# Ordering of the tensor engine's early maxima-row product for the first unit of the layer-3 attention against the vector engine's group statistics of pair 1

A Trainium2 kernel in raw Bass, reviewed for correctness before it was run.

## The reference

~~~python
import numpy as np
import jax
import jax.numpy as jnp
def _softmax(x, axis=-1):
    return jax.nn.softmax(x, axis=axis)
def _gelu(x):
    return jax.nn.gelu(x, approximate=True)
def _silu(x):
    return jax.nn.silu(x)
def _sigmoid(x):
    return jax.nn.sigmoid(x)
def _layernorm(x, axis=-1, eps=1e-05):
    m = jnp.mean(x, axis=axis, keepdims=True)
    v = jnp.var(x, axis=axis, keepdims=True)
    return (x - m) / jnp.sqrt(v + eps)
def _scatter_add(tgt, idx, src, axis=0):
    return tgt.at[idx].add(src)
def _segment_sum(src, seg, n):
    return jax.ops.segment_sum(src, seg, n)
kernel_name = 'mk_conv_seq_d4_conv_nchw256_r4_36d872'
def setup_inputs(seed: int=0):
    np.random.seed(seed)
    _w = jnp.asarray
    def _rec_inputs():
        import jax
        import jax.numpy as jnp
        _gk = jax.random.key(seed)
        x = -0.0002928 + 1 * jax.random.normal(jax.random.fold_in(_gk, 1), (4, 64, 16, 16), jnp.float32)
        return x
    x = _rec_inputs()
    def _L0_conv_setup():
        import jax, jax.numpy as jnp
        import numpy as np
        B, C, HID, H, W = (4, 64, 32, 16, 16)
        key = jax.random.key(seed)
        ks = jax.random.split(key, 7)
        x = jax.random.normal(ks[0], (B, C, H, W), dtype=jnp.float32)
        Wq = jax.random.normal(ks[1], (HID, C), dtype=jnp.float32) * 0.02
        bq = jax.random.normal(ks[2], (HID,), dtype=jnp.float32) * 0.02
        Wk = jax.random.normal(ks[3], (HID, C), dtype=jnp.float32) * 0.02
        bk = jax.random.normal(ks[4], (HID,), dtype=jnp.float32) * 0.02
        Wv = jax.random.normal(ks[5], (C, C), dtype=jnp.float32) * 0.02
        bv = jax.random.normal(ks[6], (C,), dtype=jnp.float32) * 0.02
        return {'x': x, 'Wq': Wq, 'bq': bq, 'Wk': Wk, 'bk': bk, 'Wv': Wv, 'bv': bv}
    _L0_conv_all = _L0_conv_setup()
    _L0_conv_in = {k: v for k, v in _L0_conv_all.items() if k in ('Wq', 'bq', 'Wk', 'bk', 'Wv', 'bv')}
    del _L0_conv_all
    def _L1_conv_setup():
        import jax, jax.numpy as jnp
        import numpy as np
        key = jax.random.key(seed)
        ks = jax.random.split(key, 8)
        B, C, W, H = (4, 64, 16, 16)
        Ck = C // 8
        x = jax.random.normal(ks[0], (B, C, W, H), dtype=jnp.float32)
        sf = (6.0 / (C + Ck)) ** 0.5
        sh = (6.0 / (C + C)) ** 0.5
        Wf = jax.random.uniform(ks[1], (Ck, C), jnp.float32, -sf, sf)
        Wg = jax.random.uniform(ks[2], (Ck, C), jnp.float32, -sf, sf)
        Wh = jax.random.uniform(ks[3], (C, C), jnp.float32, -sh, sh)
        bf = jnp.zeros((Ck,), jnp.float32)
        bg = jnp.zeros((Ck,), jnp.float32)
        bh = jnp.zeros((C,), jnp.float32)
        gamma = jax.random.uniform(ks[4], (1,), jnp.float32) * 0.5
        return {'x': x, 'Wf': Wf, 'bf': bf, 'Wg': Wg, 'bg': bg, 'Wh': Wh, 'bh': bh, 'gamma': gamma}
    _L1_conv_all = _L1_conv_setup()
    _L1_conv_in = {k: v for k, v in _L1_conv_all.items() if k in ('Wf', 'bf', 'Wg', 'bg', 'Wh', 'bh', 'gamma')}
    del _L1_conv_all
    def _L2_conv_setup():
        import jax, jax.numpy as jnp
        import numpy as np
        key = jax.random.key(seed)
        kx, kq, kk, kv = jax.random.split(key, 4)
        B, C, H, W = (4, 64, 16, 16)
        scale = 1.0 / np.sqrt(C)
        return {'x': jax.random.normal(kx, (B, C, H, W), dtype=jnp.float32), 'Wq': jax.random.normal(kq, (C, C), dtype=jnp.float32) * scale, 'Wk': jax.random.normal(kk, (C, C), dtype=jnp.float32) * scale, 'Wv': jax.random.normal(kv, (C, C), dtype=jnp.float32) * scale, 'gamma': jnp.ones((1,), dtype=jnp.float32) * 0.1}
    _L2_conv_all = _L2_conv_setup()
    _L2_conv_in = {k: v for k, v in _L2_conv_all.items() if k in ('Wq', 'Wk', 'Wv', 'gamma')}
    del _L2_conv_all
    def _L3_conv_setup():
        import jax, jax.numpy as jnp
        import numpy as np
        CHANNELS = 64
        HEADS = 8
        GROUPS = 32
        EPS = 1e-05
        key = jax.random.key(seed)
        ks = jax.random.split(key, 9)
        c = CHANNELS
        s = 1.0 / np.sqrt(c)
        return {'x': jax.random.normal(ks[0], (2, c, 16, 16), dtype=jnp.float32), 'gn_w': jnp.ones((c,), jnp.float32), 'gn_b': jnp.zeros((c,), jnp.float32), 'qkv_w': jax.random.normal(ks[1], (3 * c, c), jnp.float32) * s, 'qkv_b': jnp.zeros((3 * c,), jnp.float32), 'proj_w': jax.random.normal(ks[2], (c, c), jnp.float32) * s, 'proj_b': jnp.zeros((c,), jnp.float32), 'gproj_w': jax.random.normal(ks[3], (c, c), jnp.float32) * s, 'gproj_b': jnp.zeros((c,), jnp.float32)}
    _L3_conv_all = _L3_conv_setup()
    _L3_conv_in = {k: v for k, v in _L3_conv_all.items() if k in ('gn_w', 'gn_b', 'qkv_w', 'qkv_b', 'proj_w', 'proj_b', 'gproj_w', 'gproj_b')}
    del _L3_conv_all
    return {'x': x, 'L0_conv_Wq': _L0_conv_in['Wq'], 'L0_conv_bq': _L0_conv_in['bq'], 'L0_conv_Wk': _L0_conv_in['Wk'], 'L0_conv_bk': _L0_conv_in['bk'], 'L0_conv_Wv': _L0_conv_in['Wv'], 'L0_conv_bv': _L0_conv_in['bv'], 'L1_conv_Wf': _L1_conv_in['Wf'], 'L1_conv_bf': _L1_conv_in['bf'], 'L1_conv_Wg': _L1_conv_in['Wg'], 'L1_conv_bg': _L1_conv_in['bg'], 'L1_conv_Wh': _L1_conv_in['Wh'], 'L1_conv_bh': _L1_conv_in['bh'], 'L1_conv_gamma': _L1_conv_in['gamma'], 'L2_conv_Wq': _L2_conv_in['Wq'], 'L2_conv_Wk': _L2_conv_in['Wk'], 'L2_conv_Wv': _L2_conv_in['Wv'], 'L2_conv_gamma': _L2_conv_in['gamma'], 'L3_conv_gn_w': _L3_conv_in['gn_w'], 'L3_conv_gn_b': _L3_conv_in['gn_b'], 'L3_conv_qkv_w': _L3_conv_in['qkv_w'], 'L3_conv_qkv_b': _L3_conv_in['qkv_b'], 'L3_conv_proj_w': _L3_conv_in['proj_w'], 'L3_conv_proj_b': _L3_conv_in['proj_b'], 'L3_conv_gproj_w': _L3_conv_in['gproj_w'], 'L3_conv_gproj_b': _L3_conv_in['gproj_b']}
def reference(x, L0_conv_Wq, L0_conv_bq, L0_conv_Wk, L0_conv_bk, L0_conv_Wv, L0_conv_bv, L1_conv_Wf, L1_conv_bf, L1_conv_Wg, L1_conv_bg, L1_conv_Wh, L1_conv_bh, L1_conv_gamma, L2_conv_Wq, L2_conv_Wk, L2_conv_Wv, L2_conv_gamma, L3_conv_gn_w, L3_conv_gn_b, L3_conv_qkv_w, L3_conv_qkv_b, L3_conv_proj_w, L3_conv_proj_b, L3_conv_gproj_w, L3_conv_gproj_b):
    import jax
    import jax.numpy as jnp
    def _L0_conv_ref(x, Wq, bq, Wk, bk, Wv, bv):
        import jax, jax.numpy as jnp
        import numpy as np
        B, C, HID, H, W = (4, 64, 32, 16, 16)
        b, c, h, w = x.shape
        n = h * w
        xf = x.reshape(b, c, n)
        q = jnp.einsum('bcn,oc->bon', xf, Wq) + bq[None, :, None]
        k = jnp.einsum('bcn,oc->bon', xf, Wk) + bk[None, :, None]
        v = jnp.einsum('bcn,oc->bon', xf, Wv) + bv[None, :, None]
        energy = jnp.einsum('bhi,bhj->bij', q, k)
        weight = jax.nn.softmax(energy, axis=-1)
        attn = jnp.einsum('bcj,bij->bci', v, weight)
        return x + attn.reshape(b, c, h, w)
    def _L1_conv_ref(x, Wf, bf, Wg, bg, Wh, bh, gamma):
        import jax, jax.numpy as jnp
        import numpy as np
        B, C, W, H = x.shape
        N = W * H
        xf = x.reshape(B, C, N)
        f = jnp.einsum('kc,bcn->bkn', Wf, xf) + bf[None, :, None]
        g = jnp.einsum('kc,bcn->bkn', Wg, xf) + bg[None, :, None]
        h = jnp.einsum('oc,bcn->bon', Wh, xf) + bh[None, :, None]
        attn = jax.nn.softmax(jnp.einsum('bki,bkj->bij', f, g), axis=-1)
        sa = jnp.einsum('bcj,bji->bci', h, attn).reshape(B, C, W, H)
        return gamma[0] * sa + x
    def _L2_conv_ref(x, Wq, Wk, Wv, gamma):
        import jax, jax.numpy as jnp
        import numpy as np
        B, C, H, W = x.shape
        N = H * W
        xt = x.reshape(B, C, N)
        q = jnp.einsum('oc,bcn->bon', Wq, xt)
        k = jnp.einsum('oc,bcn->bon', Wk, xt)
        v = jnp.einsum('oc,bcn->bon', Wv, xt)
        energy = jnp.einsum('bon,bom->bnm', q, k)
        attn = jax.nn.softmax(energy, axis=-1)
        out = jnp.einsum('bcm,bnm->bcn', v, attn).reshape(B, C, H, W)
        return gamma * out + x
    def _L3_conv_ref(x, gn_w, gn_b, qkv_w, qkv_b, proj_w, proj_b, gproj_w, gproj_b):
        import jax, jax.numpy as jnp
        import numpy as np
        CHANNELS = 64
        HEADS = 8
        GROUPS = 32
        EPS = 1e-05
        b, c, h, w = x.shape
        n = h * w
        hd = c // HEADS
        scale = hd ** (-0.5)
        xg = x.reshape(b, GROUPS, -1)
        mu = jnp.mean(xg, axis=-1, keepdims=True)
        var = jnp.mean((xg - mu) ** 2, axis=-1, keepdims=True)
        xn = ((xg - mu) * jax.lax.rsqrt(var + EPS)).reshape(b, c, h, w)
        xn = xn * gn_w[None, :, None, None] + gn_b[None, :, None, None]
        gfeat = jnp.mean(xn, axis=(2, 3))
        gfeat = gfeat @ gproj_w.T + gproj_b
        qkv = jnp.einsum('bchw,oc->bohw', xn, qkv_w) + qkv_b[None, :, None, None]
        q, k, v = (qkv[:, :c], qkv[:, c:2 * c], qkv[:, 2 * c:])
        q = q.reshape(b, HEADS, hd, n).transpose(0, 1, 3, 2)
        k = k.reshape(b, HEADS, hd, n) + gfeat.reshape(b, HEADS, hd, 1) * 0.1
        v = v.reshape(b, HEADS, hd, n).transpose(0, 1, 3, 2)
        attn = jax.nn.softmax(jnp.einsum('bhnd,bhdm->bhnm', q, k) * scale, axis=-1)
        out = jnp.einsum('bhnm,bhmd->bhnd', attn, v)
        out = out.transpose(0, 1, 3, 2).reshape(b, c, h, w)
        out = jnp.einsum('bchw,oc->bohw', out, proj_w) + proj_b[None, :, None, None]
        out = out + gfeat[:, :, None, None] * 0.1
        return out + x
    def _gn(v, G=32, eps=1e-05):
        B_, C_, H_, W_ = v.shape
        g = v.reshape(B_, G, C_ // G, H_, W_)
        m = jnp.mean(g, axis=(2, 3, 4), keepdims=True)
        s = jnp.var(g, axis=(2, 3, 4), keepdims=True)
        return ((g - m) / jnp.sqrt(s + eps)).reshape(v.shape)
    def _ln_c(v, eps=1e-06):
        m = jnp.mean(v, axis=1, keepdims=True)
        s = jnp.var(v, axis=1, keepdims=True)
        return (v - m) / jnp.sqrt(s + eps)
    def _ln_t(v, eps=1e-05):
        m = jnp.mean(v, axis=-1, keepdims=True)
        s = jnp.var(v, axis=-1, keepdims=True)
        return (v - m) / jnp.sqrt(s + eps)
    def _to_tokens(v):
        B_, C_, H_, W_ = v.shape
        return v.reshape(B_, C_, H_ * W_).transpose(0, 2, 1)
    def _from_tokens(t, like):
        B_, C_, H_, W_ = like.shape
        return t.transpose(0, 2, 1).reshape(B_, C_, H_, W_)
    x = _L0_conv_ref(x, L0_conv_Wq, L0_conv_bq, L0_conv_Wk, L0_conv_bk, L0_conv_Wv, L0_conv_bv)
    x = _L1_conv_ref(x, L1_conv_Wf, L1_conv_bf, L1_conv_Wg, L1_conv_bg, L1_conv_Wh, L1_conv_bh, L1_conv_gamma)
    x = _L2_conv_ref(x, L2_conv_Wq, L2_conv_Wk, L2_conv_Wv, L2_conv_gamma)
    x = _L3_conv_ref(x, L3_conv_gn_w, L3_conv_gn_b, L3_conv_qkv_w, L3_conv_qkv_b, L3_conv_proj_w, L3_conv_proj_b, L3_conv_gproj_w, L3_conv_gproj_b)
    return x
_drawn_inputs = setup_inputs
def setup_inputs(seed=0):
    import zlib
    import numpy as np
    out = dict(_drawn_inputs(seed))
    spreads = {'L1_conv_bf': (0.0, 0.614),
     'L1_conv_bg': (0.0, 0.8),
     'L1_conv_bh': (0.0, 0.367),
     'L3_conv_gn_w': (1.0, 0.2),
     'L3_conv_gn_b': (0.0, 0.1),
     'L3_conv_qkv_b': (0.0, 0.1),
     'L3_conv_proj_b': (0.0, 0.1),
     'L3_conv_gproj_b': (0.0, 0.8)}
    factors = {'L0_conv_Wq': 8.0,
     'L0_conv_bq': 8.0,
     'L0_conv_Wk': 8.0,
     'L0_conv_bk': 8.0,
     'L0_conv_Wv': 3.95,
     'L3_conv_gproj_w': 5.68}
    for name, (base, spread) in spreads.items():
        noise = np.random.default_rng([zlib.crc32(name.encode()), seed]).standard_normal(out[name].shape)
        drawn = base * np.exp(spread * noise) if base else spread * noise
        out[name] = jnp.asarray(drawn.astype(out[name].dtype))
    for name, factor in factors.items():
        out[name] = (out[name] * factor).astype(out[name].dtype)
    return out
~~~

## The kernel before

This version failed with a data race:

~~~text
PsumBankConflict: PSUM bank conflict (core 0): PE WRITE(PS0) and the earlier DVE READ(PS0) both use PSUM bank 2, partitions 0-31, and nothing orders them: the earlier instruction is DVE instruction #61 and engine PE is only synchronized with DVE instructions through #58. Two engines may not access one 2048-byte PSUM bank within the same 32-partition quadrant at the same time, reads included and whether or not their bytes overlap (here partitions 0-127 on DVE and 0-127 on PE): the bank is one single-ported RAM per partition and the hardware does not arbitrate. On trn2 the NEFF runs to completion and NRT reports TRAINIUM_NC_ERROR_TYPE_PSUM_COLLISION (NRT_EXEC_COMPLETED_WITH_ERR, code 1004), a colliding read can return corrupted data and a colliding Activation or DVE write is mostly dropped; measured for every pairing of a PE write, an Activation read or write and a DVE read or write in one block, clean across quadrants and across banks. Order the two with a semaphore wait, or put them on different banks. (neuron-cc's scheduler fences such pairs, in a pass concourse does not run; Tile serializes the accesses to each PSUM bank.)
[cut]
~~~

Parts that the change does not touch are left out, as marked.

~~~python
from contextlib import ExitStack
import numpy as np
import concourse.bass as bass
from concourse import mybir
B, C, N = 4, 64, 256
PAIRS = 2
P = 128
HALF = N // 2
HID0 = 32
HID1 = 8
HEADS, HD = 8, 8
GROUP = 2
KINDS3 = 3
Q_LOW = (2, 3)
K_LOW = (1, 3)
QUAD = 32
MAXROW = KINDS3 * HD
HPG = P // QUAD
HALF_QUAD = QUAD // 2
V_GROUP = HPG * QUAD + HALF_QUAD
EPS = 1e-5
VALUES0 = 4
GROUPS = [
# ... lines 24 to 29 left out
COLS = ["b0", "b1", "bv0", "gamma1", "gamma2", "bq3", "bk3", "ones_rows",
# ... lines 31 to 40 left out
def conv_attention_chain(nc: bass.Bass, x: bass.AP, pack: bass.AP, out: bass.AP):
    f32, f32r = mybir.dt.float32, mybir.dt.float32r
    ALU, ACT, AX = mybir.AluOpType, mybir.ActivationFunctionType, mybir.AxisListType
# ... lines 44 to 46 left out
    R = range(PAIRS)
    UNITS = 4 * PAIRS
    with ExitStack() as ctx:
        def sb(name, shape, dt=f32):
            return ctx.enter_context(nc.sbuf_tensor(name, shape, dt))
        def pair_sb(name, shape, dt=f32):
            return [sb(f"{name}{p}", shape, dt) for p in R]
        def pair_sem(name):
            return [ctx.enter_context(nc.semaphore(f"{name}{p}")) for p in R]
        W = sb("W", [P, width])
# ... lines 57 to 67 left out
        X = pair_sb("X", [P, N])
# ... lines 69 to 71 left out
        V = pair_sb("V", [P, 2, P])
        VS = pair_sb("VS", [P, 2, P])
        NM = [[sb(f"NM{p}{b}", [P, 2]) for b in range(2)] for p in R]
        SUM = pair_sb("SUM", [P, 2, 2])
        RS = pair_sb("RS", [P, 2, 2])
        RB = pair_sb("RB", [P, N])
        ATT = pair_sb("ATT", [P, N])
        E = [[sb(f"E{p}{b}", [P, 2, N]) for b in range(2)] for p in R]
        ET = [[sb(f"ET{p}{b}", [P, 2, N]) for b in range(2)] for p in R]
        ST6 = pair_sb("ST6", [P, 6])
        MV = pair_sb("MV", [P, 2])
        GM = pair_sb("GM", [P, 9])
        half_pow = sb("half_pow", [P, 1])
        XN = pair_sb("XN", [P, N])
        QH, QL = pair_sb("QH", [P, N], f32r), pair_sb("QL", [P, N], f32r)
        KH, KL = pair_sb("KH", [P, N], f32r), pair_sb("KL", [P, N], f32r)
        sel = {k: sb(f"sel_{k}", [P, 2, HEADS, QUAD], f32r) for k in ("qh", "ql", "kh", "kl")}
        QKS = [sb(f"QKS{i}", [P, 2, N], f32r) for i in range(4)]
        QSA = [sb(f"QSA{i}", [P, N], f32r) for i in range(2)]
        NM3 = [sb(f"NM3{i}", [P, 2, HPG]) for i in range(2)]
        AUGW = [sb(f"AUGW{i}", [P, 2, P], f32r) for i in range(2)]
        E3 = [sb(f"E3{i}", [P, HPG, 2, N]) for i in range(3)]
        VA = pair_sb("VA", [P, 2 * 2 * 2, V_GROUP])
        OS = [sb(f"OS{i}", [P, 2, N]) for i in range(2)]
        R3 = [sb(f"R3{i}", [P, 4, HPG]) for i in range(2)]
        ON = sb("ON", [P, 2, 2, C])
        OT = sb("OT", [P, N])
        TB = [sb(f"TB{i}", [P, N]) for i in range(2)]
        RB3 = [sb(f"RB3{i}", [P, 2 * N // QUAD]) for i in range(2)]
        OB = [sb(f"OB{i}", [P, N]) for i in range(2)]
        Y = pair_sb("Y", [P, N])
        PS = [ctx.enter_context(nc.psum_tensor(f"PS{p}", [P, 2048], f32)) for p in R]
# ... lines 104 to 118 left out
        w_loaded = [ctx.enter_context(nc.semaphore(f"w_loaded{g}")) for g in range(len(GROUPS))]
        prep_vector = ctx.enter_context(nc.semaphore("prep_vector"))
        ones_set = ctx.enter_context(nc.semaphore("ones_set"))
        idle_set = ctx.enter_context(nc.semaphore("idle_set"))
        prep_pool = ctx.enter_context(nc.semaphore("prep_pool"))
        q_made, k_made, v_made = pair_sem("q_made"), pair_sem("k_made"), pair_sem("v_made")
        q_out, k_out, v_out = pair_sem("q_out"), pair_sem("k_out"), pair_sem("v_out")
        a2_made = ctx.enter_context(nc.semaphore("a2_made"))
        a2_out = ctx.enter_context(nc.semaphore("a2_out"))
# ... lines 128 to 137 left out
        x_new = pair_sem("x_new")
        stat = pair_sem("stat")
        group_mean, rstd, xn_out, gfeat_made = (pair_sem(n) for n in
                                                ("group_mean", "rstd", "xn_out", "gfeat_made"))
        q_high, q_low, k_high, k_low = (pair_sem(n) for n in ("q_high", "q_low", "k_high", "k_low"))
        stacked, stack_out, scores3, maxima3, max_high, max_parts = (
            ctx.enter_context(nc.semaphore(n)) for n in
            ("stacked", "stack_out", "scores3", "maxima3", "max_high", "max_parts"))
        aug_made, aug_out, scores_t, exps3, mixed3 = (
            ctx.enter_context(nc.semaphore(n)) for n in
            ("aug_made", "aug_out", "scores_t", "exps3", "mixed3"))
        o_out, turned3, recips3, on_out = (
            ctx.enter_context(nc.semaphore(n))
            for n in ("o_out", "turned3", "recips3", "on_out"))
        blocks_turned, block_recips, blocks_divided, rows_back = (
            ctx.enter_context(nc.semaphore(n))
            for n in ("blocks_turned", "block_recips", "blocks_divided", "rows_back"))
        second_norm = ctx.enter_context(nc.semaphore("second_norm"))
        first_high, first_parts, first_rows, first_out = (
            ctx.enter_context(nc.semaphore(n)) for n in
            ("first_high", "first_parts", "first_rows", "first_out"))
        out_bias_made = ctx.enter_context(nc.semaphore("out_bias_made"))
        back_made, ot_out = (ctx.enter_context(nc.semaphore(n)) for n in ("back_made", "ot_out"))
# ... lines 161 to 193 left out
        ZEROED = 2 * PAIRS + len(sel) + 1
        PREPARED = ZEROED + PAIRS + 1 + 2 * KINDS3
        @block.gpsimd
        def _(pool):
# ... lines 198 to 216 left out
            def group_rstd(p):
                pool.wait_ge(stat[p], (5, 6)[p])
                pool.tensor_tensor(GM[p][:, 3:4], GM[p][:, 2:3], half_pow[:, :], ALU.pow)\
                    .then_inc(rstd[p], 1)
# ... lines 221 to 228 left out
            def parts_of_maxima(u):
                heads = slice(2, HPG) if u == 0 else slice(0, HPG)
                rows, maxima_u = rows_of_maxima(u)[:, :, heads], NM3[u % 2][:, :, heads]
                pool.wait_ge(maxima3, 2 * u + 2)
                if u >= 2:
                    pool.wait_ge(aug_made, u - 1)
                pool.tensor_copy(rows[:, :, :, MAXROW], maxima_u).then_inc(max_high, 1)
                pool.wait_ge(max_high, u + 1)
                pool.tensor_tensor(rows[:, :, :, MAXROW + 1], maxima_u,
                                   rows[:, :, :, MAXROW].bitcast(f32), ALU.subtract)\
                    .then_inc(max_parts, 1)
            def second_factors():
                m = GM[1]
                pool.wait_ge(rstd[1], 1)
                pool.tensor_tensor(m[:, 4:5], m[:, 3:4], col("gn_w"), ALU.mult)\
                    .then_inc(second_norm, 1)
                pool.wait_ge(second_norm, 1)
                pool.tensor_scalar(m[:, 5:6], m[:, 8:9], m[:, 4:5], col("gn_b"), ALU.mult,
                                   ALU.subtract).then_inc(second_norm, 1)
            def second_normalised():
                m = GM[1]
                pool.wait_ge(second_norm, 2)
                pool.tensor_scalar(m[:, 6:7], MV[1][:, 0:1], m[:, 4:5], m[:, 5:6], ALU.mult,
                                   ALU.subtract).then_inc(second_norm, 1)
                pool.tensor_scalar(XN[1][:, :], X[1][:, :], m[:, 4:5], m[:, 5:6], ALU.mult,
                                   ALU.subtract).then_inc(xn_out[1], 1)
            group_rstd(0)
            parts_of_first()
            group_rstd(1)
            second_factors()
            parts_of_maxima(0)
            second_normalised()
            for u in range(1, UNITS):
                parts_of_maxima(u)
        @block.tensor
        def _(pe):
            def keep_clock(n, bank):
                for _ in range(n):
                    pe.matmul(bank[:, 0:N], idle[:, 0:P], idle[:, :], start=True, stop=True)
            def idle_rows():
                for r, bank in ((2, bank_d[0]), (3, bank_d[1])):
                    rows = slice(r * QUAD, (r + 1) * QUAD)
                    pe.matmul(bank[:, 0:N], idle[rows, 0:P].bitcast(f32),
                              idle[rows, :].bitcast(f32), start=True, stop=True)
            def halves(t, rows, half):
                return t[rows, half * HALF:(half + 1) * HALF]
            def values(layer, tokens, p):
                if layer == 0:
                    pe.wait_ge(w_loaded[VALUES0], 16)
                bank = v3_bank if layer == 3 else bank_c[p][:, 0:N]
                if layer == 3 and p == 1:
                    pe.wait_ge(stat[1], 8)
                    pe.wait_ge(aug_out, 2)
                for half in range(2):
                    mm = pe.matmul(bank[:, half * P:(half + 1) * P],
                                   tokens[:, half * HALF:(half + 1) * HALF], w(f"wv{layer}"),
                                   start=True, stop=True)
                mm.then_inc(v_made[p], 1)
            def values1(p):
                if p == 0:
                    pe.wait_ge(ones_set, 1)
                for half in range(2):
                    to = bank_c[p][:, N + half * P:N + (half + 1) * P]
                    pe.matmul(to, one_rows[:, :], w("vb1"), start=True, stop=False)
                    mm = pe.matmul(to, X[p][:, half * HALF:(half + 1) * HALF], w("wv1"),
                                   start=False, stop=True)
                mm.then_inc(v_made[p], 1)
            def spread_reciprocals(layer, p):
                pe.wait_ge(recips[p], layer + 1)
                if layer == 0 and p == 1:
                    pe.wait_ge(rows_out[0], 1)
                elif layer == 2:
                    pe.wait_ge(rows_out[1 - p], 1 + p)
                for half in range(2):
                    at = p * N + half * HALF
                    for b in range(2):
                        mm = pe.matmul(bank_d[1][b * C:(b + 1) * C, at:at + HALF],
                                       RS[p][:, b, half:half + 1].broadcast_to([P, C]),
                                       ident, start=True, stop=True)
                mm.then_inc(rows_made[p], 1)
            def project(layer, p):
                if layer == 0:
                    pe.wait_ge(x_loaded[p], 16)
                    if p == 0:
                        pe.wait_ge(w_loaded[0], 16)
                else:
                    if p == 0:
                        pe.wait_ge(w_loaded[layer], 16)
                    pe.wait_ge(x_new[p], layer)
                if layer == 2 and p == 0:
                    pe.wait_ge(a2_out, 1)
                lhs = A2[:, :] if layer == 2 else w(f"w{layer}")
                pe.matmul(bank_a[p][:, 0:N], lhs, X[p][:, :], start=True, stop=True)\
                    .then_inc(q_made[p], 1)
            def query_key_product():
                pe.wait_ge(w_loaded[2], 16)
                pe.matmul(bank_d[0][:, 0:P], w("nq2"), w("nk2"), start=True, stop=True)\
                    .then_inc(a2_made, 1)
            def out_bias_product():
                pe.wait_ge(w_loaded[3], 16)
                pe.matmul(bank_d[0][:, P:P + 1], w("wp3"), col("bv3"), start=True,
                          stop=True).then_inc(out_bias_made, 1)
            def score(layer, p):
                pe.wait_ge(q_out[p], layer + 1)
                if layer < 2:
                    pe.wait_ge(k_out[p], layer + 1)
                lhs = Qs[p]
                rhs = X[p] if layer == 2 else K0s[p]
                size = C if layer == 2 else QUAD
                for half in range(2):
                    for b in range(2):
                        rows = slice(b * size, (b + 1) * size)
                        bank = (bank_a, bank_b)[b][p]
                        mm = pe.matmul(bank[:, half * N:(half + 1) * N], halves(lhs, rows, half),
                                       rhs[rows, :], start=True, stop=True)
                        if half == 1:
                            mm.then_inc(scores[p], 1)
                    if layer == 0:
                        idle_rows()
            def turn(layer, b, p):
                bank = (bank_a, bank_b)[b][p]
                pe.wait_ge(exps[p], 2 * layer + b + 1)
                if layer == 0 and p == 0 and b == 0:
                    pe.wait_ge(w_loaded[1], 16)
                for m in range(2):
                    for n in range(2):
                        tp = pe.transpose(bank[:, m * N + n * HALF:m * N + (n + 1) * HALF],
                                          E[p][b][:, n, m * HALF:(m + 1) * HALF], ident)
                tp.then_inc(turned[p], 1)
            def mix(layer, p):
                pe.wait_ge(v_out[p], layer + 1)
                if layer != 1:
                    pe.wait_ge(turned_out[p], layer // 2 + 1)
                    pe.wait_ge(turned_out1[p], layer // 2 + 1)
                lhs, rhs = (VS[p], E[p]) if layer == 1 else (V[p], ET[p])
                for m in range(2):
                    for b in range(2):
                        mm = pe.matmul(bank_c[p][b * C:(b + 1) * C, 0:N],
                                       lhs[:, m, b * C:(b + 1) * C], rhs[b][:, m, :],
                                       start=(m == 0), stop=(m == 1))
                mm.then_inc(mixed[p], 1)
            def group_means(p):
                pe.wait_ge(stat[p], 2)
                if p == 1:
                    pe.wait_ge(v_out[0], 4)
                pe.matmul(mean_banks[p][:, 0:2], w("gavg"), MV[p][:, :], start=True, stop=True)\
                    .then_inc(group_mean[p], 1)
            def project3(p):
                if p == 0:
                    pe.wait_ge(w_loaded[3], 16)
                    pe.wait_ge(stat[0], 8)
                else:
                    pe.wait_ge(second_norm, 3)
                pe.matmul(mean_banks[p][:, 0:1], w("wg3"), GM[p][:, 6:7], start=True, stop=True)\
                    .then_inc(gfeat_made[p], 1)
                if p == 1:
                    return
                pe.wait_ge(xn_out[p], 1)
                pe.matmul(k3_banks[p], w("wk3"), XN[p][:, :], start=True, stop=True)\
                    .then_inc(k_made[p], 1)
                pe.matmul(q3_banks[p], w("wq3"), XN[p][:, :], start=True, stop=True)\
                    .then_inc(q_made[p], 1)
            def stack(u):
                p, b, g = u // 4, u // 2 % 2, u % 2
                if u == 0:
                    pe.wait_ge(prep_pool, PREPARED)
                else:
                    pe.wait_ge(stack_out, u)
                if u > 5:
                    pe.wait_ge(o_out, u - 4)
                if u == 4:
                    pe.wait_ge(q_low[1], 1)
                for i, side, hi, lo, high, low in ((1, "k", KH, KL, k_high, k_low),
                                                   (0, "q", QH, QL, q_high, q_low)):
                    if u % 4 == 0:
                        pe.wait_ge(high[p], 1)
                        pe.wait_ge(low[p], 1)
                    for part, t in (("h", hi), ("l", lo)):
                        lhs = sel[side + part][:, b, g * HPG:(g + 1) * HPG, :]
                        mm = pe.matmul(stack_bank[:, i * N:(i + 1) * N],
                                       lhs.rearrange("c h r -> c (h r)"), t[p][:, :],
                                       start=(part == "h"), stop=(part == "l"))
                mm.then_inc(stacked, 1)
            def score3(u, two):
                pe.wait_ge(stack_out, u + 1)
                if u > 0:
                    pe.wait_ge(maxima3, 2 * u - 1 + two)
                elif two == 1:
                    pe.wait_ge(x_new[1], 3)
                bank = score_bank(two)
                for half in range(2):
                    for j in (2 * two, 2 * two + 1):
                        rows = slice(j * QUAD, j * QUAD + MAXROW)
                        at = (j % 2) * 2 * N + half * N
                        mm = pe.matmul(bank[:, at:at + N],
                                       QKS[u % 4][rows, 0, half * HALF:(half + 1) * HALF],
                                       QKS[u % 4][rows, 1, :], start=True, stop=True)
                mm.then_inc(scores3, 1)
            def max_rows_first():
                pe.wait_ge(first_parts, 1)
                for half in range(2):
                    mm = pe.matmul(row_bank[:, half * HALF:(half + 1) * HALF],
                                   AUGW[0][:, half, :], ident_r[:, :], start=True, stop=True)
                mm.then_inc(first_rows, 1)
            def max_rows(u):
                pe.wait_ge(max_parts, u + 1)
                if u == 0:
                    pe.wait_ge(first_out, 1)
                if u == 1:
                    pe.wait_ge(stat[1], 8)
                elif u > 1:
                    pe.wait_ge(o_out, 1)
                for half in range(2):
                    mm = pe.matmul(row_bank[:, half * HALF:(half + 1) * HALF],
                                   AUGW[u % 2][:, half, :], ident_r[:, :], start=True, stop=True)
                mm.then_inc(aug_made, 1)
            def score_t(u, two):
                if u == 0 and two == 0:
                    pe.wait_ge(first_out, 1)
                else:
                    pe.wait_ge(aug_out, u + 1)
                if u == 0 and two == 0:
                    pe.wait_ge(turned_out[1], 2)
                    pe.wait_ge(turned_out1[1], 2)
                elif u == 6 and two == 1:
                    pe.wait_ge(maxima3, 2 * UNITS)
                elif u == 7:
                    pe.wait_ge(exps3, 13 + two)
                else:
                    pe.wait_ge(exps3, 2 * u + two)
                for m in range(2):
                    for j in (2 * two, 2 * two + 1):
                        rows = slice(j * QUAD, (j + 1) * QUAD)
                        at = (j % 2) * 2 * N + m * N
                        mm = pe.matmul(t_of(u, two)[:, at:at + N],
                                       QKS[u % 4][rows, 1, m * HALF:(m + 1) * HALF],
                                       QSA[u % 2][rows, :], start=True, stop=True)
                mm.then_inc(scores_t, 1)
            def mix3(u):
                p, b, g = u // 4, u // 2 % 2, u % 2
                pe.wait_ge(exps3, 2 * u + 2)
                pe.wait_ge(v_out[p], 4)
                if u == 0:
                    pe.wait_ge(aug_out, 2)
                    pe.wait_ge(v_out[1], 4)
                elif u < 4:
                    pe.wait_ge(stack_out, u + 5)
                elif u == 4:
                    pe.wait_ge(maxima3, 2 * UNITS - 1)
                if u == 6:
                    pe.wait_ge(aug_out, UNITS)
                for m in range(2):
                    for j in range(HPG):
                        mm = pe.matmul(mix_of(u)[j * QUAD:(j + 1) * QUAD, :],
                                       weights_of(p, m, b, g, j), E3[u % 3][:, j, m, :],
                                       start=(m == 0 and (p == 0 or g == 0)),
                                       stop=(m == 1 and (p == 0 or g == 1)))
                mm.then_inc(mixed3, 1)
            def turn3(batch):
                pe.wait_ge(o_out, 4)
                if batch == 0:
                    pe.wait_ge(stack_out, UNITS)
                else:
                    pe.wait_ge(maxima3, 2 * UNITS - 1)
                for g in range(2):
                    for half in range(2):
                        at = (2 * g + half) * P
                        tp = pe.transpose(turned_bank(batch)[:, at:at + P],
                                          OS[batch][:, g, half * HALF:(half + 1) * HALF], ident)
                tp.then_inc(turned3, 1)
            def back3():
                pe.wait_ge(on_out, 2)
                for half in range(2):
                    tp = pe.transpose(stack_bank[:, half * HALF:(half + 1) * HALF],
                                      ON[:, half, :, :].rearrange("q b c -> q (b c)"), ident)
                tp.then_inc(back_made, 1)
            def out3():
                pe.wait_ge(ot_out, 1)
                pe.matmul(stack_bank[:, 0:N], w("wp3"), OT[:, :], start=True, stop=True)\
                    .then_inc(proj_made[0], 1)
            def out_rows(batch):
                p, b = divmod(batch, 2)
                pe.wait_ge(rows_back, batch - 1)
                pe.wait_ge(exps3, 2 * UNITS - 1)
                pe.matmul(out_banks[p][b * C:(b + 1) * C, 0:N], w("wp3_rows"), OB[b][:, :],
                          start=True, stop=True).then_inc(proj_made[p], 1)
            def project_second():
                pe.wait_ge(stack_out, 4)
                pe.wait_ge(xn_out[1], 1)
                pe.matmul(k3_banks[1], w("wk3"), XN[1][:, :], start=True, stop=True)\
                    .then_inc(k_made[1], 1)
                pe.matmul(q3_banks[1], w("wq3"), XN[1][:, :], start=True, stop=True)\
                    .then_inc(q_made[1], 1)
            pe.wait_ge(idle_set, 1)
            keep_clock(9, bank_d[0])
            project(0, 0)
            project(0, 1)
            keep_clock(1, bank_d[0])
            score(0, 0)
            score(0, 1)
            values(0, X[0], 0)
            values(0, X[1], 1)
            keep_clock(3, bank_d[0])
            turn(0, 0, 0)
            turn(0, 1, 0)
            spread_reciprocals(0, 0)
            mix(0, 0)
            query_key_product()
            turn(0, 0, 1)
            project(1, 0)
            turn(0, 1, 1)
            score(1, 0)
            spread_reciprocals(0, 1)
            mix(0, 1)
            values1(0)
            project(1, 1)
            mix(1, 0)
            score(1, 1)
            project(2, 0)
            score(2, 0)
            values1(1)
            values(2, X[0], 0)
            out_bias_product()
            turn(2, 0, 0)
            mix(1, 1)
            turn(2, 1, 0)
            project(2, 1)
            spread_reciprocals(2, 0)
            score(2, 1)
            mix(2, 0)
            keep_clock(4, bank_b[0])
            turn(2, 0, 1)
            values(2, X[1], 1)
            group_means(0)
            turn(2, 1, 1)
            spread_reciprocals(2, 1)
            keep_clock(6, bank_b[0])
            project3(0)
            mix(2, 1)
            stack(0)
            values(3, XN[0], 0)
            score3(0, 0)
            score3(0, 1)
            stack(1)
            group_means(1)
            keep_clock(4, bank_b[1])
            score3(1, 0)
            max_rows_first()
            stack(2)
            score3(1, 1)
            score_t(0, 0)
            max_rows(0)
            stack(3)
            score3(2, 0)
            project3(1)
            score_t(0, 1)
            project_second()
            max_rows(1)
            score3(2, 1)
            values(3, XN[1], 1)
            score_t(1, 0)
            score3(3, 0)
            mix3(0)
            score_t(1, 1)
            score3(3, 1)
            max_rows(2)
            stack(4)
            score_t(2, 0)
            score3(4, 0)
            stack(5)
            score_t(2, 1)
            max_rows(3)
            score3(4, 1)
            mix3(1)
            score_t(3, 0)
            score3(5, 0)
            stack(6)
            max_rows(4)
            score_t(3, 1)
            score3(5, 1)
            mix3(2)
            score_t(4, 0)
            score3(6, 0)
            stack(7)
            max_rows(5)
            score_t(4, 1)
            score3(6, 1)
            mix3(3)
            score_t(5, 0)
            score3(7, 0)
            turn3(0)
            max_rows(6)
            score_t(5, 1)
            score3(7, 1)
            mix3(4)
            score_t(6, 0)
            score_t(6, 1)
            max_rows(7)
            mix3(5)
            score_t(7, 0)
            score_t(7, 1)
# ... lines 630 to 637 left out
        def _(act):
# ... lines 639 to 671 left out
            def high_parts(p):
                act.wait_ge(k_made[p], 1)
                act.wait_ge(stat[p], (9, 7)[p])
                if p == 1:
                    act.wait_ge(q_made[1], 4)
# ... lines 677 to 778 left out
        def _(dve):
# ... lines 780 to 823 left out
            def small(p, n, ins):
                ins.then_inc(stat[p], 1)
                dve.wait_ge(stat[p], n)
            def statistics(p):
                dve.wait_ge(x_new[p], 3)
                small(p, 1, dve.bn_stats(ST6[p][:, :], X[p][:, :]))
                small(p, 2, dve.bn_aggr(MV[p][:, :], ST6[p][:, :]))
            def group_variance(p):
                m = GM[p]
                dve.wait_ge(group_mean[p], 1)
                if p == 1:
                    dve.tensor_copy(m[:, 8:9], mean_banks[1][:, 0:1]).then_inc(stat[1], 1)
                dve.tensor_tensor(m[:, 0:1], MV[p][:, 0:1], mean_banks[p][:, 0:1], ALU.subtract)\
                    .then_inc(stat[p], 1)
                small(p, 4 + p, dve.tensor_scalar(m[:, 7:8], mean_banks[p][:, 1:2], EPS, None,
                                                  ALU.add))
                small(p, 5 + p, dve.scalar_tensor_tensor(m[:, 2:3], m[:, 0:1], m[:, 0:1], m[:, 7:8],
                                                     ALU.mult, ALU.add))
            def normalise():
# ... lines 843 to 847 left out
                dve.scalar_tensor_tensor(m[:, 6:7], MV[p][:, 0:1], m[:, 4:5], m[:, 5:6],
                                         ALU.mult, ALU.subtract).then_inc(stat[p], 1)
                dve.tensor_scalar(XN[p][:, :], X[p][:, :], m[:, 4:5], m[:, 5:6], ALU.mult,
                                  ALU.subtract).then_inc(xn_out[p], 1)
# ... lines 852 to 856 left out
            def global_feature(p):
# ... lines 858 to 861 left out
                for column, i in ((2, 0), (1, 1)):
                    dve.scalar_tensor_tensor(m[:, column:column + 1], mean_banks[p][:, 0:1], 0.1,
                                             feature_bias[:, i:i + 1], ALU.mult, ALU.add)\
                        .then_inc(stat[p], 1)
            def low_queries(p):
                dve.wait_ge(q_high[p], 1)
# ... lines 868 to 1007 left out
def packed(i):
# ... lines 1009 to 1044 left out
    pack[0:1, where["vb1"][0]:where["vb1"][0] + P] = np.tile(i["L1_conv_bh"], 2)
    column("b0", np.concatenate([np.tile(i["L0_conv_bq"], 2), np.tile(i["L0_conv_bk"], 2)]))
# ... lines 1047 to 1050 left out
    column("bv0", np.tile(i["L0_conv_bv"], 2))
    column("gamma1", i["L1_conv_gamma"][0])
    column("gamma2", i["L2_conv_gamma"][0])
    column("bq3", np.tile(qkv_b[0:C], 2))
    column("bk3", np.tile(qkv_b[C:2 * C], 2))
    column("bv3", np.tile(qkv_b[2 * C:], 2))
    for name, v in (("gn_w", i["L3_conv_gn_w"]), ("gn_b", i["L3_conv_gn_b"]),
                    ("proj_b", i["L3_conv_proj_b"]), ("gproj_b", i["L3_conv_gproj_b"])):
        column(name, np.tile(v, 2))
# ... lines 1060 to 1066 left out
def kernel(**inputs):
# ... lines 1068 to 1072 left out
    args = [nc.dram_tensor(n, a.shape, mybir.dt.from_np(a.dtype), kind="ExternalInput").ap()
            for n, a in arrays.items()]
    args.append(nc.dram_tensor("out", (B, C, 16, 16), mybir.dt.float32, kind="ExternalOutput").ap())
# ... lines 1076 to 1078 left out
~~~

## The change

The first unit's row maxima are handled in two parts, so that the transposed scores of its first two heads can start before the maxima of the other two are turned into rows. `max_rows_first` turns the first two heads' maxima into rows in `row_bank`, a PSUM bank that also holds the group means of pair 1. The change makes the tensor engine wait until the vector engine has finished its reads of those means in `group_variance(1)`. It uses the existing `stat[1]` count, so no new semaphore is needed.

~~~diff
--- before.py
+++ after.py
@@ -425,8 +425,9 @@
                                        QKS[u % 4][rows, 1, :], start=True, stop=True)
                 mm.then_inc(scores3, 1)
             def max_rows_first():
                 pe.wait_ge(first_parts, 1)
+                pe.wait_ge(stat[1], 5)
                 for half in range(2):
                     mm = pe.matmul(row_bank[:, half * HALF:(half + 1) * HALF],
                                    AUGW[0][:, half, :], ident_r[:, :], start=True, stop=True)
                 mm.then_inc(first_rows, 1)
~~~

## The check

The check is the build for the chip, then a run in the instruction-level simulator with its race detector on. The run must end, and the outputs must be finite and agree with the reference within bounds. The ways it can end:

A. it passes
B. a data race: two accesses to the same memory (SBUF, PSUM or DRAM) that nothing orders, a PSUM bank conflict among them
C. a semaphore race: a wait that different increments can meet, or an increment or clear that is not ordered with a wait and can change what the wait sees
D. deadlock or hang: instructions wait on each other for ever, whether the build finds the cycle, the simulator stops, or the run times out
E. NaN or inf turns up in an output or on the way
F. wrong values: finite, but they differ from the reference by more than the check allows
G. a read of memory that was never written or still holds another tile's data, or an access out of bounds
H. the build refuses the kernel: no space, an operand or instruction that the hardware rules do not allow, or a check of the builder such as low-precision accumulation
I. the chip stops the program with an error

## The review, before the run

**The reported conflict.** `group_means(1)` writes `mean_banks[1]`, and DVE reads it in `group_variance(1)`. The waits in `values(3, XN[1], 1)` on `stat[1]` 8 and `aug_out` 2 indicate that `mean_banks[1]`, `v3_bank` and `row_bank` share one bank. The Trainium skill's "PSUM — Partial Sum Buffer" says two engines may not be in one bank and quadrant together, reads included.

Counts on `stat[1]`:
- `statistics` gives 1 and 2.
- The copy of `mean_banks[1][:, 0:1]` gives 3, and the subtract gives 4.
- The `EPS` add, `small(p, 4 + p, ...)`, gives 5.
- The last op, at 6, reads only SBUF.

So 5 is the exact threshold: it covers all three PSUM reads. Before the split, `max_rows(0)` got this order through Pool, since `group_rstd(1)` waits for `stat[1]` at 6 before `parts_of_maxima(0)`. `parts_of_first()` runs ahead of `group_rstd(1)`, so the early product lacked it.

**Semaphore meaning.** Every visible increment of `stat[1]` is by DVE in program order. No clear is visible. Safe.

**Deadlock.** `group_means(1)` precedes `max_rows_first()` on PE. The failing run had already executed DVE #61 before the PE write. The remaining ops of `group_variance(1)` wait only on `stat[1]` itself. The new wait closes no cycle.

**`row_bank`, first to second product.** `max_rows(0)` waits for `first_out` at 1. `max_rows(1)` follows `score_t(0, 1)`, which waits for `aug_out` at 1, and itself waits for `stat[1]` at 8. Safe.

**`AUGW[0]`, least trusted.** `max_rows_first` reads `AUGW[0][:, half, :]`, all 128 columns, including the `MAXROW` columns of heads 2 and 3. Pool's `parts_of_maxima(0)` writes the maxima columns of `heads = slice(2, HPG)`, which by the double-buffer pattern lie in `AUGW[0]`.

Its waits are `maxima3` at 2 and then `max_high`. The guard against overwriting a buffer PE still reads is `if u >= 2: pe`-side `aug_made`, written `pool.wait_ge(aug_made, u - 1)`, and u = 0 skips it. No visible Pool line waits for `first_rows` or `first_out`.

`maxima3` at 2 needs only `score3(0, 1)`, which PE issues before `max_rows_first`. The new wait holds PE, not Pool. The write is ordered after the PE read only if DVE waits for `first_rows` before producing the second maximum.

The PE order argues against that. `score3(1, 1)`, which needs `maxima3` at 2, stands before `score_t(0, 0)`, which needs `first_out`. This suggests that DVE takes maxima (0, 1) first and consumes the early rows afterwards. The numbers would come out right, because rows of heads 2 and 3 in the early product are presumably unused, but the bytes overlap with no order.

**`project3(1)` against the second readout of `row_bank`.** PE runs `max_rows(0)`, `stack(3)`, `score3(2, 0)`, `project3(1)`, then `score_t(0, 1)`. Only that last call waits for `aug_out` at 1.

`project3(1)` writes `mean_banks[1][:, 0:1]` on all 128 partitions of the shared bank, after `second_norm` at 3. That chain is on Pool and never sees the readout that raises `aug_out`. `score3(2, 0)` contributes `maxima3` at 3 and `stack_out` at 3. These help only if the readout's engine performs it before maxima (1, 0) or before the third stack copy. `score_t(0, 0)` now waits for `first_out` and not for `aug_out`, so it gives no order here. This is a second possible bank conflict.

**Other places.** Shapes, dtypes and arithmetic are unchanged. `score_t(0, 0)` reads quadrants 0 and 1 of `QSA[0]`; the later readout should touch only the other two. No new memory is read, so uninitialised data is no new risk. The two doubtful orders depend on DVE and ACT lines not shown, and no visible line closes them. The earlier run stopped at the bank conflict, so later ones were not exercised.

Chances: A 34%, B 59%, C 1%, D 2%, E 0.5%, F 2%, G 0.5%, H 0.5%, I 0.5%.

Forecast: B.

## The result

The version failed with a data race.

~~~text
RaceCondition: Single-core race (core 0)
WRITE(AUGW0) without proper synchronization with prior op READ(AUGW0) which is PE instruction #183, but this WRITE is only synchronized with PE instructions through #174.
Prior Instruction I-398 :  PE Matmult wait:S[stat1]>=5 out=[dt.float32@PS0_set+1280:[[2048, 128], [1, 128]]] in=[dt.float32r@ident_r_set:[[128, 128], [1, 128]], dt.float32r@AUGW0_set:[[256, 128], [1, 128]]] start_tensor_calc=True stop_tensor_calc=True tile_size=(128, 128) tile_position=(0, 0) 
Current Instruction I-99 :  PL TensorCopy wait:S[maxima3]>=2 out=[dt.float32r@AUGW0_set+88:[[256, 128], [128, 2], [32, 2]]] in=[dt.float32@NM30_set+2:[[8, 128], [4, 2], [1, 2]]]  update:S[max_high]++1
~~~

## The repair

A later version passed the same check. Against the failing version:

~~~diff
--- before.py
+++ after.py
@@ -224,18 +224,20 @@
                 pool.tensor_copy(rows[:, :, :, MAXROW], maxima_u).then_inc(first_high, 1)
                 pool.wait_ge(first_high, 1)
                 pool.tensor_tensor(rows[:, :, :, MAXROW + 1], maxima_u,
                                    rows[:, :, :, MAXROW].bitcast(f32), ALU.subtract)\
                     .then_inc(first_parts, 1)
             def parts_of_maxima(u):
                 heads = slice(2, HPG) if u == 0 else slice(0, HPG)
                 rows, maxima_u = rows_of_maxima(u)[:, :, heads], NM3[u % 2][:, :, heads]
                 pool.wait_ge(maxima3, 2 * u + 2)
+                if u == 0:
+                    pool.wait_ge(first_rows, 1)
                 if u >= 2:
                     pool.wait_ge(aug_made, u - 1)
                 pool.tensor_copy(rows[:, :, :, MAXROW], maxima_u).then_inc(max_high, 1)
                 pool.wait_ge(max_high, u + 1)
                 pool.tensor_tensor(rows[:, :, :, MAXROW + 1], maxima_u,
                                    rows[:, :, :, MAXROW].bitcast(f32), ALU.subtract)\
                     .then_inc(max_parts, 1)
             def second_factors():
                 m = GM[1]
@@ -373,18 +375,19 @@
                     pe.wait_ge(v_out[0], 4)
                 pe.matmul(mean_banks[p][:, 0:2], w("gavg"), MV[p][:, :], start=True, stop=True)\
                     .then_inc(group_mean[p], 1)
             def project3(p):
                 if p == 0:
                     pe.wait_ge(w_loaded[3], 16)
                     pe.wait_ge(stat[0], 8)
                 else:
                     pe.wait_ge(second_norm, 3)
+                    pe.wait_ge(aug_out, 1)
                 pe.matmul(mean_banks[p][:, 0:1], w("wg3"), GM[p][:, 6:7], start=True, stop=True)\
                     .then_inc(gfeat_made[p], 1)
                 if p == 1:
                     return
                 pe.wait_ge(xn_out[p], 1)
                 pe.matmul(k3_banks[p], w("wk3"), XN[p][:, :], start=True, stop=True)\
                     .then_inc(k_made[p], 1)
                 pe.matmul(q3_banks[p], w("wq3"), XN[p][:, :], start=True, stop=True)\
                     .then_inc(q_made[p], 1)
~~~

## Which parts matter

Each of these was run through the same check:

- only the part of the repair at lines 233 to 233 (from `if u >= 2:`) of the failing version: failed with a data race ("PsumBankConflict: PSUM bank conflict (core 0): PE WRITE(PS0) and the earlier DVE READ(PS0) both use PSUM bank 2, partitions 64-95, and nothing orders them: the earlier instruction is DVE instruction #66 and engine PE is only synchronized with DVE instructions through #65. Two engines may not access one 2048-byte PSUM bank within the same 32-partition quadrant at the same time, reads included and whether or not their bytes overlap (here partitions 64-127 on DVE and 0-127 on PE): the bank is one single-ported RAM per partition and the hardware does not arb")
- only the part of the repair at lines 382 to 382 (from `pe.matmul(mean_banks[p][:, 0:1], w("wg3"), GM[p][:, 6:7], start=True, `) of the failing version: failed with a data race, as before

## Why

**The fault.** `max_rows_first` reads both halves of `AUGW[0]` in full through `AUGW[0][:, half, :]`. Pool's `parts_of_maxima(0)` writes two heads' maxima into the same buffer, and nothing holds that write back until the read is done. Pool's waits before the copy are those of its earlier steps and `pool.wait_ge(maxima3, 2 * u + 2)`, which is 2 for u = 0. The guard against overwriting a buffer that PE still reads, `pool.wait_ge(aug_made, u - 1)`, stands under `if u >= 2:`, so u = 0 skips it.

**The message, in elements.** `MAXROW` is 3 × 8 = 24 and `QUAD` is 32. The maxima columns of heads 2 and 3 are 2 × 32 + 24 = 88 and 3 × 32 + 24 = 120. The Pool copy writes `AUGW0_set+88:[[256, 128], [128, 2], [32, 2]]`, which is columns 88 and 120 of both halves. The PE matmul carries `wait:S[stat1]>=5` and reads `AUGW0_set:[[256, 128], [1, 128]]`. It is the half = 0 trip of `max_rows_first`, and it reads columns 0 to 127. The two overlap.

**Instructions #174 and #183.** PE runs `group_means(1)` (1 matmul), `keep_clock(4, bank_b[1])` (4), `score3(1, 0)` (4), then `max_rows_first`. If the numbering counts matmuls and not waits, #183 is the first matmul of `max_rows_first`. The eight before it are #175 to #182, and #174 is `group_means(1)`.

That is what Pool can know. `group_rstd(1)` waits for `stat[1]` at 6, and DVE reaches 6 only after its wait on `group_mean[1]`. `maxima3` at 2 adds nothing later than #174, so DVE did not wait for the early product before the second maximum.

**The change under review.** `pe.wait_ge(stat[1], 5)` cures the earlier bank conflict and is kept. It delays PE and does nothing for Pool. The lines of the `AUGW[0]` race were the same in the version before. That run stopped at the bank conflict, so whether the race would have been reported there was not run.

**The repair.** `pool.wait_ge(first_rows, 1)` removes the reported race. `first_rows` is raised by the last matmul of `max_rows_first`, so Pool writes only after both reads. This is a real order, not a silenced check. It closes no cycle: `max_rows_first` stands before `max_rows(0)`, PE's first wait for what Pool writes here, and the repaired version ran to the end. With only the other part of the repair, the run failed as before.

`pe.wait_ge(aug_out, 1)` in `project3(1)` removes a second fault that lay behind the first. With only the Pool wait, the run failed on PSUM bank 2: a PE write of partitions 0-127 against DVE read #66 of partitions 64-127, with PE synchronized through #65. This fits `project3(1)` writing `mean_banks[1][:, 0:1]` while DVE still reads the rows that `max_rows(0)` made for the last two heads. Those rows start at element 1280 of `PS0`, and bank 2 is elements 1024 to 1535. `aug_out` at 1 marks the end of that read. Both lines are needed.

**Not settled.** The DVE readouts are left out above, so which wait gave PE its knowledge of DVE through #65 is not shown. The message also does not name the PE write as `project3(1)`. That follows from the line that cured it.

## On a chip

The reported `AUGW[0]` race would probably not change a result: by the code, columns 88 and 120 reach only rows 88 and 120 of an identity product. `score_t(0, 0)` uses rows 0 to 63 and `max_rows(0)` makes all the rows again, but the first readout is not shown. The bank conflict behind it would do harm if the two accesses met in time: the Trainium skill's "PSUM — Partial Sum Buffer" says that such a collision ends in error 1004 and mostly gives the reader wrong data.

## The review in hindsight

The review was right in letter and in place. It named `AUGW[0]` as least trusted, and the deciding step was "The new wait holds PE, not Pool", together with seeing that u = 0 skips the `aug_made` guard. It also found the second fault, `project3(1)` against the readout of `row_bank`, which the partial run showed.

One inference was weak. It took the place of `score3(1, 1)` before `score_t(0, 0)` as a sign that DVE makes the second maximum before it consumes the early rows. `score3(1, 1)` stands after `max_rows_first` on PE, so DVE could have waited for `first_rows` before that maximum, and with `group_variance(1)` earlier on DVE no printed line would make that a deadlock. The position did not decide it; the run did.

The review had the firmer step too: it said that the write is ordered after the read only if DVE waits for `first_rows` before the second maximum. It did not add that the printed lines take Pool, through `group_rstd(1)`, no further than `group_means(1)`, nine matmuls before the read. The quotation "`if u >= 2: pe`-side `aug_made`" is garbled, although the real line follows it.

## What to carry to other kernels

When one product is split into an early part and a full part over the same buffer, check the write that fills the rest of the buffer against the early read. A guard written as `if u >= 2` covers reuse by later trips and not the new early reader. A wait added to the reader orders the reader after something; it does not hold back the next writer. After a conflict on a shared PSUM bank is cured, follow every later write to that bank against every readout, because the first error ends the run and hides the next.
